# A change to a kernel

A Trainium2 kernel in Tile for eight cores. Each change is traced through the code before it is run; then its result is given, and at the end why.

## The reference

~~~python
import numpy as np
import jax
import jax.numpy as jnp
def _softmax(x, axis=-1):
    return jax.nn.softmax(x, axis=axis)
def _gelu(x):
    return jax.nn.gelu(x, approximate=True)
def _silu(x):
    return jax.nn.silu(x)
def _sigmoid(x):
    return jax.nn.sigmoid(x)
def _layernorm(x, axis=-1, eps=1e-05):
    m = jnp.mean(x, axis=axis, keepdims=True)
    v = jnp.var(x, axis=axis, keepdims=True)
    return (x - m) / jnp.sqrt(v + eps)
def _scatter_add(tgt, idx, src, axis=0):
    return tgt.at[idx].add(src)
def _segment_sum(src, seg, n):
    return jax.ops.segment_sum(src, seg, n)
kernel_name = 'mk_macaron_d1_jaxref_r8_82bf64'
def setup_float32(seed: int=0):
    np.random.seed(seed)
    _w = jnp.asarray
    def _L0_attn_setup():
        import jax, jax.numpy as jnp
        import numpy as np
        GAMMA = 0.96875
        H = 128
        B = 4
        L = 256
        key = jax.random.key(0)
        k0, k1, k2, k3, k4 = jax.random.split(key, 5)
        x = jax.random.normal(k0, (B, L, H), dtype=jnp.float32)
        weight_q = jax.random.normal(k1, (H, H), dtype=jnp.float32) / H
        weight_k = jax.random.normal(k2, (H, H), dtype=jnp.float32) / H
        weight_v = jax.random.normal(k3, (H, H), dtype=jnp.float32) / H
        theta = jax.random.normal(k4, (H,), dtype=jnp.float32) / H
        return {'x': x, 'weight_q': weight_q, 'weight_k': weight_k, 'weight_v': weight_v, 'theta': theta}
    _L0_attn_in = _L0_attn_setup()
    def _L0_ffn_setup():
        import jax, jax.numpy as jnp
        import numpy as np
        B, S, D, H, E, F, K = (2, 128, 128, 16, 8, 512, 2)
        EPS = 1e-05
        def _layernorm(x, g, b):
            mu = jnp.mean(x, axis=-1, keepdims=True)
            var = jnp.mean(jnp.square(x - mu), axis=-1, keepdims=True)
            return (x - mu) * jax.lax.rsqrt(var + EPS) * g + b
        key = jax.random.key(0)
        ks = jax.random.split(key, 12)
        w = lambda k, shape: jax.random.normal(k, shape, dtype=jnp.float32) * 0.02
        return {'x': jax.random.normal(ks[0], (B, S, D), dtype=jnp.float32), 'ln1_g': jnp.ones((D,), jnp.float32), 'ln1_b': jnp.zeros((D,), jnp.float32), 'ln2_g': jnp.ones((D,), jnp.float32), 'ln2_b': jnp.zeros((D,), jnp.float32), 'Wq': w(ks[1], (D, D)), 'Wk': w(ks[2], (D, D)), 'Wv': w(ks[3], (D, D)), 'Wo': w(ks[4], (D, D)), 'Wg': w(ks[5], (D, E)), 'W1': w(ks[6], (E, D, F)), 'b1': jnp.zeros((E, F), jnp.float32), 'W2': w(ks[7], (E, F, D)), 'b2': jnp.zeros((E, D), jnp.float32)}
    _L0_ffn_in = _L0_ffn_setup()
    _d = {'L0_attn_x': _L0_attn_in['x'], 'L0_attn_weight_q': _L0_attn_in['weight_q'], 'L0_attn_weight_k': _L0_attn_in['weight_k'], 'L0_attn_weight_v': _L0_attn_in['weight_v'], 'L0_attn_theta': _L0_attn_in['theta'], 'L0_ffn_ln1_g': _L0_ffn_in['ln1_g'], 'L0_ffn_ln1_b': _L0_ffn_in['ln1_b'], 'L0_ffn_ln2_g': _L0_ffn_in['ln2_g'], 'L0_ffn_ln2_b': _L0_ffn_in['ln2_b'], 'L0_ffn_Wq': _L0_ffn_in['Wq'], 'L0_ffn_Wk': _L0_ffn_in['Wk'], 'L0_ffn_Wv': _L0_ffn_in['Wv'], 'L0_ffn_Wo': _L0_ffn_in['Wo'], 'L0_ffn_Wg': _L0_ffn_in['Wg'], 'L0_ffn_W1': _L0_ffn_in['W1'], 'L0_ffn_b1': _L0_ffn_in['b1'], 'L0_ffn_W2': _L0_ffn_in['W2'], 'L0_ffn_b2': _L0_ffn_in['b2']}
    _x0 = _d['L0_attn_x']
    _d['L0_attn_x'] = jax.random.normal(jax.random.fold_in(jax.random.key(0), 1), (4, 1024, 128), dtype=_x0.dtype)
    del _x0
    return _d
def reference_float32(L0_attn_x, L0_attn_weight_q, L0_attn_weight_k, L0_attn_weight_v, L0_attn_theta, L0_ffn_ln1_g, L0_ffn_ln1_b, L0_ffn_ln2_g, L0_ffn_ln2_b, L0_ffn_Wq, L0_ffn_Wk, L0_ffn_Wv, L0_ffn_Wo, L0_ffn_Wg, L0_ffn_W1, L0_ffn_b1, L0_ffn_W2, L0_ffn_b2):
    def _L0_attn_ref(x, weight_q, weight_k, weight_v, theta):
        import jax, jax.numpy as jnp
        import numpy as np
        GAMMA = 0.96875
        H = 128
        B = 4
        L = 256
        Bb, Ll, Hh = x.shape
        dt = x.dtype
        seq = jnp.arange(1, Ll + 1, dtype=dt)
        zero = jnp.asarray(0.0, dtype=dt)
        thetas = jnp.exp(zero * seq[:, None] * theta[None, :])
        theta_conj = thetas
        q = jnp.matmul(x, weight_q) * thetas[None]
        k = jnp.matmul(x, weight_k) * theta_conj[None]
        v = jnp.matmul(x, weight_v)
        n = jnp.arange(Ll)
        diff = n[:, None] - n[None, :]
        D = jnp.where(diff >= 0, jnp.asarray(GAMMA, dt) ** diff.astype(dt), jnp.zeros((), dt))
        scores = jnp.einsum('bid,bjd->bij', q, k) * D[None]
        return jnp.einsum('bij,bjd->bid', scores, v)
    def _L0_ffn_ref(x, ln1_g, ln1_b, ln2_g, ln2_b, Wq, Wk, Wv, Wo, Wg, W1, b1, W2, b2):
        import jax, jax.numpy as jnp
        import numpy as np
        B, S, D, H, E, F, K = (2, 128, 128, 16, 8, 512, 2)
        EPS = 1e-05
        def _layernorm(x, g, b):
            mu = jnp.mean(x, axis=-1, keepdims=True)
            var = jnp.mean(jnp.square(x - mu), axis=-1, keepdims=True)
            return (x - mu) * jax.lax.rsqrt(var + EPS) * g + b
        Bb, Ss, Dd = x.shape
        Dh = Dd // H
        h = _layernorm(x, ln1_g, ln1_b)
        q = (h @ Wq).reshape(Bb, Ss, H, Dh)
        k = (h @ Wk).reshape(Bb, Ss, H, Dh)
        v = (h @ Wv).reshape(Bb, Ss, H, Dh)
        scores = jnp.einsum('bqhd,bkhd->bhqk', q, k) / jnp.sqrt(jnp.float32(Dh))
        attn = jax.nn.softmax(scores, axis=-1)
        ctx = jnp.einsum('bhqk,bkhd->bqhd', attn, v).reshape(Bb, Ss, Dd)
        x = x + ctx @ Wo
        m = _layernorm(x, ln2_g, ln2_b)
        xt = m.reshape(-1, Dd)
        T = xt.shape[0]
        probs = jax.nn.softmax(xt @ Wg, axis=-1)
        wts, idx = jax.lax.top_k(probs, K)
        wts = wts / jnp.sum(wts, axis=-1, keepdims=True)
        h1 = jax.nn.gelu(jnp.einsum('td,edf->etf', xt, W1) + b1[:, None, :])
        ye = jnp.einsum('etf,efd->etd', h1, W2) + b2[:, None, :]
        sel = ye[idx, jnp.arange(T)[:, None], :]
        moe_out = jnp.sum(wts[..., None] * sel, axis=1).reshape(Bb, Ss, Dd)
        return x + moe_out
    x = L0_attn_x
    x = x + 0.5 * _L0_ffn_ref(_layernorm(x, axis=-1), L0_ffn_ln1_g, L0_ffn_ln1_b, L0_ffn_ln2_g, L0_ffn_ln2_b, L0_ffn_Wq, L0_ffn_Wk, L0_ffn_Wv, L0_ffn_Wo, L0_ffn_Wg, L0_ffn_W1, L0_ffn_b1, L0_ffn_W2, L0_ffn_b2)
    x = x + _L0_attn_ref(_layernorm(x, axis=-1), L0_attn_weight_q, L0_attn_weight_k, L0_attn_weight_v, L0_attn_theta)
    x = x + 0.5 * _L0_ffn_ref(_layernorm(x, axis=-1), L0_ffn_ln1_g, L0_ffn_ln1_b, L0_ffn_ln2_g, L0_ffn_ln2_b, L0_ffn_Wq, L0_ffn_Wk, L0_ffn_Wv, L0_ffn_Wo, L0_ffn_Wg, L0_ffn_W1, L0_ffn_b1, L0_ffn_W2, L0_ffn_b2)
    return x
_drawn_inputs = setup_float32
def setup_float32(seed=0):
    import zlib
    import numpy as np
    out = dict(_drawn_inputs(seed))
    spreads = {'L0_ffn_ln1_g': (1.0, 0.6),
     'L0_ffn_ln1_b': (0.0, 0.8),
     'L0_ffn_ln2_g': (1.0, 0.6),
     'L0_ffn_ln2_b': (0.0, 0.737),
     'L0_ffn_b1': (0.0, 0.799),
     'L0_ffn_b2': (0.0, 0.444)}
    factors = {'L0_ffn_Wq': 8.0, 'L0_ffn_Wk': 8.0, 'L0_ffn_Wv': 8.0, 'L0_ffn_Wo': 8.0, 'L0_ffn_W1': 3.011}
    for name, (base, spread) in spreads.items():
        noise = np.random.default_rng([zlib.crc32(name.encode()), seed]).standard_normal(out[name].shape)
        drawn = base * np.exp(spread * noise) if base else spread * noise
        out[name] = jnp.asarray(drawn.astype(out[name].dtype))
    for name, factor in factors.items():
        out[name] = (out[name] * factor).astype(out[name].dtype)
    return out
def setup_inputs():
    return {k: jnp.asarray(v).astype(jnp.bfloat16) for k, v in setup_float32(0).items()}
def reference(**inputs):
    out = reference_float32(**{k: v.astype(jnp.float32) for k, v in inputs.items()})
    return jax.tree.map(lambda v: v.astype(jnp.bfloat16), out)
~~~

## The kernel

This version passes the check below.

~~~python
import contextlib
import numpy as np
import concourse.bass as bass
from concourse import mybir
F32 = mybir.dt.float32
FR = mybir.dt.float32r
BF = mybir.dt.bfloat16
I32 = mybir.dt.int32
AF = mybir.ActivationFunctionType
ALU = mybir.AluOpType
AX = mybir.AxisListType
ET = mybir.EngineType
PSUM = bass.MemoryType.PSUM
EPS = 1e-5
GAMMA = 0.96875
SHIFT = 40.0
RL_LO, RL_HI = 1e-36, 1e30
NE = 8
def input_shard_spec():
    return {"L0_attn_x": (("core_a", "core_b"), None, None)}
def _consts():
    p = np.arange(128)
    i256 = np.concatenate([2 * p, 2 * p + 1])
    ident = np.eye(128)
    esel = (p[:, None] == (32 * np.arange(4)[None, :] + 8)).astype(np.float64)
    dk = []
    for tk in range(2):
        diff = i256[None, :] - (2 * p + tk)[:, None]
        dk.append(np.where(diff >= 0, GAMMA ** np.maximum(diff, 0).astype(np.float64), 0.0))
    grow = np.broadcast_to((GAMMA ** (i256 + 1.0))[None, :], (128, 256))
    aug = (p % 32 == 16).astype(np.float64)[:, None]
    slot = [((p % 32) // 8 == k).astype(np.float64)[:, None] * 8.0 ** -0.5 for k in range(2)]
    e127 = (p == 127).astype(np.float64)[:, None]
    one = np.ones((128, 1))
    cols = [-SHIFT * aug, aug, e127, 1 - e127, -e127, -0.5 * one, one, 0 * one,
            GAMMA ** (255.0 - 2 * p)[:, None], GAMMA ** (254.0 - 2 * p)[:, None], EPS * EPS * one] + slot
    c0 = np.concatenate([ident] + cols + [esel], axis=1)
    c1 = np.concatenate(dk + [grow], axis=1)
    coef = np.zeros((2, 128, 3))
    coef[0, :] = [0.0, 1.0, 0.0]
    coef[1, :] = [1.0, GAMMA ** 512.0, 1.0]
    return c0.astype(np.float32), c1.astype(np.float32), coef.astype(np.float32)
class Serial:
    dry, sem, n = False, None, 0
    def __init__(self):
        self.sbuf, self.psum = {}, {}
class Eng:
    def __init__(self, engine, serial, alt=None):
        self.engine, self.serial, self.alt = engine, serial, alt or engine
    def __getattr__(self, name):
        ser = self.serial
        engine = self.engine if ser.sem is None else self.alt
        fn = getattr(engine, name)
        if ser.dry:
            return lambda *args, **kw: None
        if ser.sem is None:
            return fn
        def call(*args, **kw):
            if name in ("matmul", "transpose"):
                engine.wait_ge(ser.sem, ser.n)
                fn(*args, **kw).then_inc(ser.sem, 1)
            else:
                fn(*args, **kw)._wait_ge(ser.sem, ser.n).then_inc(ser.sem, 1)
            ser.n += 1
        return call
class Pool:
    def __init__(self, pool, own, serial):
        self.pool, self.own, self.serial = pool, own, serial
    def tile(self, shape, dtype, tag, name, **kw):
        ser = self.serial
        if not ser.dry and ser.sem is None:
            return self.pool.tile(shape, dtype, tag=tag, name=name, **kw)
        if self.own is None:
            base = ser.psum.get("S" if tag == "S" else "pv")
            if base is None:
                return _Any()
            n = int(np.prod(shape[1:]))
            ax = ["a%d" % i for i in range(len(shape) - 1)]
            return base[0:shape[0], 0:n].rearrange("p (%s) -> p %s" % (" ".join(ax), " ".join(ax)), **dict(zip(ax[1:], shape[2:])))
        if tag not in ser.sbuf:
            ser.sbuf[tag] = self.own.tile(shape, dtype, name="fb_" + tag)
        return ser.sbuf[tag]
class _Any:
    def __getitem__(self, key):
        return self
    def rearrange(self, *args, **kw):
        return self
class Pipe:
    def __init__(self):
        self.step, self.seq, self.pend, self.done, self.light = 0, 0, [], set(), set()
    def later(self, delta, fn, light=False):
        self.seq += 1
        light |= fn in self.light
        self.pend.append((self.step + delta, self.seq, fn, light))
    def pop(self, limit):
        rdy = min((x for x in self.pend if x[0] <= limit), default=None)
        if rdy is None:
            return False
        self.pend.remove(rdy)
        rdy[2]()
        return rdy
    def slot(self):
        heavy = False
        while True:
            rdy = min((x for x in self.pend if x[0] <= self.step), default=None)
            if rdy is None or (heavy and not rdy[3]):
                return
            heavy |= not rdy[3]
            self.pop(self.step)
    def need(self, *keys):
        while not self.done.issuperset(keys):
            self.pop(min(x[0] for x in self.pend))
    def due(self):
        while self.pop(self.step):
            pass
    def flush(self):
        while self.pend:
            self.step = max(self.step, min(x[0] for x in self.pend))
            self.due()
    def run(self, items, tail=None):
        n = len(items)
        def front(ix):
            ix = [items[i] for i in ix if i < n]
            for h in range(2):
                for it in ix:
                    it.front(h)
            for it in ix:
                it.act()
        front([0])
        front([1])
        self.due()
        self.step += 0.1
        front([2])
        for i in range(1, n, 2):
            front([i + 2, i + 3])
            self.slot()
            if tail and i == n - 1:
                tail[0]()
            ix = [items[i - 1], items[i]]
            for h in range(2):
                for it in ix:
                    it.back(h)
            for it in ix:
                it.end()
            self.step += 2
            if tail and i == n - 1:
                break
            while self.pop(self.step - 2):
                pass
            self.slot()
        if tail:
            tail[1]()
def kernel(tc, ins, outs):
    nc = tc.nc
    serial = Serial()
    V, S, G, T = (Eng(e, serial) for e in (nc.vector, nc.scalar, nc.gpsimd, nc.tensor))
    W = Eng(nc.vector, serial, nc.gpsimd)
    c0_np, c1_np, coef_np = _consts()
    c0_d = nc.inline_tensor(c0_np, name="c0d")
    c1_d = nc.inline_tensor(c1_np, name="c1d")
    coef_d = nc.inline_tensor(coef_np, name="coefd")
    groups = [list(range(8))]
    I = {k[3:]: v for k, v in ins.items()}
    def mm(*args, **kw):
        T.matmul(*args, **kw)
    with contextlib.ExitStack() as st:
        cp = st.enter_context(tc.tile_pool(name="cp", bufs=1))
        wk = Pool(st.enter_context(tc.tile_pool(name="wk", bufs=2)), cp, serial)
        ps = Pool(st.enter_context(tc.tile_pool(name="ps", bufs=1, space=PSUM)), None, serial)
        st.enter_context(tc.manual_schedule(engines={ET.PE, ET.Activation, ET.DVE}))
        def misc(shape, dtype=F32, name="mi"):
            if not moe_phase[0]:
                return ps.tile(shape, dtype, tag="misc", name=name)
            if serial.dry:
                return _Any()
            if moe_phase[1] is None:
                moe_phase[1] = ps.tile([128, 1024], F32, tag="S", bufs=3, name="mx")
            moe_phase[2] ^= 1
            ap = moe_phase[1][:, 512 * moe_phase[2]:512 * moe_phase[2] + 512]
            if dtype != F32:
                ap = ap.bitcast(dtype)
            n = int(np.prod(shape[1:]))
            ax = ["a%d" % i for i in range(len(shape) - 1)]
            return ap[0:shape[0], 0:n].rearrange("p (%s) -> p %s" % (" ".join(ax), " ".join(ax)), **dict(zip(ax[1:], shape[2:])))
        moe_phase = [False, None, 0]
        wn = {}
        def load_w(e, n):
            wn[n] = cp.tile([128, 128], BF, name="w_" + n)
            e.dma_start(out=wn[n][:], in_=I[n][:, :])
        c0 = cp.tile([128, 145], F32, name="c0")
        nc.scalar.dma_start(out=c0[:], in_=c0_d[:])
        load_w(nc.scalar, "ffn_Wk")
        load_w(nc.scalar, "ffn_Wq")
        pid = nc.sync.partition_id()
        own = pid % 2
        oth = 1 - own
        xin = [cp.tile([128, 2, 128], BF, name=f"xin{c}") for c in range(4)]
        for c in range(4):
            o = (own, oth)[c // 2]
            nc.sync.dma_start(out=xin[c][:], in_=I["attn_x"][0, bass.ds(o * 256 + 512 * (c % 2), 256), :].rearrange("(p t) d -> p t d", t=2))
        load_w(nc.scalar, "ffn_Wv")
        S.preload_act_table_set("natural_log_exp_and_others")
        vecs = cp.tile([4, 128], BF, name="vecs")
        for i, n in enumerate(("ffn_ln1_g", "ffn_ln1_b", "ffn_ln2_g", "ffn_ln2_b")):
            G.dma_start(out=vecs[i:i + 1, :], in_=I[n][None, :])
        idf = c0[:, 0:128]
        qb, kb, e127, m127, ne127, mhalf, onec, zero = (c0[:, 128 + i:129 + i] for i in range(8))
        gv2 = c0[:, 136:138]
        eps2c = c0[:, 138:139]
        qm = [c0[:, 139 + k:140 + k] for k in range(2)]
        w1 = cp.tile([128, NE, 512], BF, name="w1")
        w2 = cp.tile([128, NE * 4, 128], BF, name="w2")
        w1v = I["ffn_W1"].rearrange("e d f -> d e f")
        w2v = I["ffn_W2"].rearrange("e (c f) d -> f (e c) d", f=128)
        for e in range(0, NE, 2):
            nc.sync.dma_start(out=w1[:, e:e + 2, :], in_=w1v[:, e:e + 2, :])
        c1 = cp.tile([128, 768], F32, name="c1")
        nc.sync.dma_start(out=c1[:], in_=c1_d[:])
        DK = c1[:, 0:512]
        grow = c1[:, 512:768]
        wop = cp.tile([128, 4, 128], BF, name="wop")
        wg = cp.tile([128, 8], BF, name="wg")
        nc.sync.dma_start(out=wg[:], in_=I["ffn_Wg"][:, :])
        b2 = cp.tile([8, 128], BF, name="b2")
        nc.sync.dma_start(out=b2[:], in_=I["ffn_b2"][:, :])
        for e in range(0, NE, 2):
            nc.sync.dma_start(out=w2[:, 4 * e:4 * e + 8, :], in_=w2v[:, 4 * e:4 * e + 8, :])
        for n in ("attn_weight_q", "attn_weight_k", "attn_weight_v"):
            load_w(nc.sync, n)
        coef = cp.tile([128, 3], F32, name="coef")
        nc.sync.dma_start(out=coef[:], in_=coef_d[bass.ds(own, 1), :, :].rearrange("o p f -> p (o f)"))
        wqp = cp.tile([128, 2, 4, 32], FR, name="wqp")
        wkp = cp.tile([128, 2, 4, 32], FR, name="wkp")
        wvr = cp.tile([128, 128], FR, name="wvr")
        esel = cp.tile([128, 4], FR, name="esel")
        idr = cp.tile([128, 128], FR, name="idr")
        idb = cp.tile([128, 128], BF, name="idb")
        zb = cp.tile([128, 1], BF, name="zb")
        V.memset(zb[:], 0.0)
        vecT = cp.tile([128, 4], F32, name="vecT")
        g1, bb1, g2, bb2 = (vecT[:, i:i + 1] for i in range(4))
        vaug = [cp.tile([128, 2, 16, 32], BF, name=f"vaug{c}") for c in range(4)]
        for c in range(4):
            G.memset(vaug[c][:], 0.0)
            G.memset(vaug[c][:, :, :, 8:9], 1.0)
        G.memset(wop[:], 0.0)
        wov = I["ffn_Wo"].rearrange("(g hh d) n -> hh d g n", g=4, hh=4)
        for hh in range(4):
            nc.sync.dma_start(out=wop[32 * hh:32 * hh + 8, :, :], in_=wov[hh])
        KT = [cp.tile([128, 2, 256], FR, name=f"KT{c}") for c in range(4)]
        QT = [[cp.tile([128, 2, 256], FR, name=f"QT{c}{k}") for k in range(2)] for c in range(2)]
        w1p = cp.tile([128, NE, 512], FR, name="w1p")
        wgp = cp.tile([128, 8], FR, name="wgp")
        pt_ = cp.tile([128, 128], BF, name="pmat")
        amat = cp.tile([128, 128], BF, name="amat")
        b1 = cp.tile([128, NE, 512], BF, name="b1")
        def b1_load():
            G.memset(b1[:], 0.0)
            nc.sync.dma_start(out=b1[127:128, :, :], in_=I["ffn_b1"][None, :, :])
        def stats(x, tag):
            bst = wk.tile([128, 2, 6], F32, tag="bst" + tag, name="bst")
            mv = wk.tile([128, 2, 2], F32, tag="mv" + tag, name="mv")
            for t in range(2):
                V.bn_stats(bst[:, t, :], x[:, t, :])
            for t in range(2):
                V.bn_aggr(mv[:, t, :], bst[:, t, :])
            return mv
        def rstd(mv, tag, forms):
            n = 2 * len(forms)
            vv = wk.tile([128, n], F32, tag="vv" + tag, name="vv")
            r = wk.tile([128, n], F32, tag="r" + tag, name="r")
            for k, (a, b) in enumerate(forms):
                W.tensor_scalar(vv[:, 2 * k:2 * k + 2], mv[:, :, 1], a, b, ALU.mult, ALU.add)
            G.tensor_tensor(r[:], vv[:], mhalf.broadcast_to([128, n]), op=ALU.pow)
            return r
        ONE, TWO = (1.0, EPS), (1.0 + EPS, EPS * EPS)
        def normalize(dst, x, mv, r, eng=None):
            for t in range(2):
                (eng or W).tensor_scalar(dst[:, t, :], x[:, t, :], mv[:, t, 0:1], r[:, t:t + 1], ALU.subtract, ALU.mult)
        def transp(n, fp):
            p = misc([128, 256], n.dtype, "pT")
            for t in range(2):
                T.transpose(p[:, 128 * t:128 * t + 128], n[:, t, :], idf if fp else idb[:])
            return p
        def exchange(src, dst, pat):
            with tc.collective(replica_groups=groups, shared_outs=[dst], sems=1) as cc:
                inc = cc.remote_dma_broadcast_einops(dst, src, remote_sem=cc.sems[0], repeat=pat)
                cc.wait_inc(cc.sems[0], inc, acquire=[dst])
        def proj_k(c):
            pipe.done.add(("k", c))
            p = misc([128, 2, 256], name="pk")
            for d in range(2):
                mm(p[:, d, :], wkp[:, d].rearrange("p j e -> p (j e)"), hT[c][:], start=True, stop=True)
            V.tensor_scalar(KT[c][:].rearrange("p d q -> p (d q)"), p[:].rearrange("p d q -> p (d q)"), kb, None, ALU.add)
        def proj_q(c):
            pipe.done.add(("q", c))
            p = misc([128, 2, 256], name="pq")
            for d in range(2):
                mm(p[:, d, :], wqp[:, d].rearrange("p j e -> p (j e)"), hT[c][:], start=True, stop=True)
            for k in range(2):
                V.tensor_scalar(QT[c][k][:].rearrange("p d q -> p (d q)"), p[:].rearrange("p d q -> p (d q)"), qm[k], qb, ALU.mult, ALU.add)
        def kq_first():
            pipe.done.update((("k", 0), ("q", 0)))
            pk = misc([128, 2, 256], name="pk0")
            pq = ps.tile([128, 2, 256], F32, tag="S", bufs=3, name="pq0")
            for d in range(2):
                for p, wp in ((pk, wkp), (pq, wqp)):
                    mm(p[:, d, :], wp[:, d].rearrange("p j e -> p (j e)"), hT[0][:], start=True, stop=True)
            V.tensor_scalar(KT[0][:].rearrange("p d q -> p (d q)"), pk[:].rearrange("p d q -> p (d q)"), kb, None, ALU.add)
            for d in range(2):
                S.activation(QT[0][0][:, d, :], pq[:, d, :], AF.Identity, bias=qb, scale=qm[0])
            kq["q"] = pq
        kq = {}
        def kq_second():
            V.tensor_scalar(QT[0][1][:].rearrange("p d q -> p (d q)"), kq["q"][:].rearrange("p d q -> p (d q)"), qm[1], qb, ALU.mult, ALU.add)
        def proj_v(c):
            pipe.done.add(("v", c))
            p = misc([128, 2, 128], name="pv_")
            for t in range(2):
                mm(p[:, t, :], hT[c][:, 128 * t:128 * t + 128], wvr[:], start=(t == 0), stop=True, skip_group_check=True)
            V.tensor_copy(vaug[c][:, :, :, 0:8], p[:].rearrange("p t (h d) -> p t h d", d=8))
        pipe = Pipe()
        def lam(f, *a):
            return lambda: f(*a)
        def at(steps, fns):
            for d, f in zip(steps, fns):
                pipe.later(d, f)
        class FFN:
            def __init__(self, f):
                self.f = f
                t = lambda n, shape, dt, **k: [wk.tile(shape, dt, tag=f"{n}{c}", name=f"{n}{f}{c}", **k) for c in range(2)]
                self.acc = t("acc", [128, 2, 128], F32)
                self.mT = t("mT", [128, 256], FR, bufs=1)
                self.w = t("w", [128, 2, 8], F32)
                self.cx = t("cx", [128, 4, 256], BF, bufs=1)
                self.rr = wk.tile([128, 8, 8], F32, tag="rr", name=f"rr{f}")
                self.u = {}
        class Att:
            def __init__(self, F, c, g, ch, hp, first, last, fresh, final, safe):
                self.__dict__.update(locals())
            def front(self, h):
                if not self.safe:
                    pipe.need(("k", self.ch), ("q", self.c))
                if h == 0:
                    self.sp = ps.tile([128, 2, 2, 256], F32, tag="S", bufs=3, name="sp")
                for j in range(2):
                    r = 32 * (2 * self.hp + j)
                    d, k = self.g // 2, self.g % 2
                    mm(self.sp[:, j, h, :], KT[self.ch][r:r + 17, d, 128 * h:128 * h + 128], QT[self.c][k][r:r + 17, d, :],
                       start=True, stop=True)
            def act(self):
                self.pt = wk.tile([128, 2, 2, 256], BF, tag="pt", bufs=5, name="pt")
                S.activation(self.pt[:], self.sp[:], AF.Exp)
            def back(self, h):
                F, g = self.F, self.g
                if not self.safe:
                    pipe.need(("v", self.ch))
                if self.first and h == 0 and self.hp == 0:
                    F.pv = ps.tile([128, 256], F32, tag="pv", name="pv")
                for j in range(2):
                    hd = 2 * self.hp + j
                    mm(F.pv[32 * hd:32 * hd + 32, :], vaug[self.ch][:, h, 4 * g + hd, :], self.pt[:, j, h, :],
                       start=(self.first and h == 0), stop=(self.last and h == 1), skip_group_check=True)
            def end(self):
                if not (self.last and self.hp == 1):
                    return
                F, g, c, key = self.F, self.g, self.c, (self.c, self.g)
                prev = F.u.get(key)
                u = wk.tile([128, 256], FR if self.final else F32, tag="u" if self.final else f"up{g}", bufs=3 if self.final else 2, name="u")
                if self.fresh:
                    V.tensor_copy(u[:], F.pv[:])
                else:
                    V.tensor_tensor(u[:], F.pv[:], prev[:], op=ALU.add)
                F.u[key] = u
                if not self.final:
                    return
                n = {}
                def norm1():
                    lp = misc([128, 2, 4], name="lT")
                    for t in range(2):
                        mm(lp[:, t, :], u[:, 128 * t:128 * t + 128], esel[:], start=(t == 0), stop=True, skip_group_check=True)
                    rT = n["rT"] = wk.tile([128, 2, 4, 32], FR, tag="rT", name="rT")
                    k = 4 * c + g
                    rr = F.rr[:, k, :] if not self.safe else wk.tile([128, 8], F32, tag="rrs", name="rrs")[:]
                    V.reciprocal(rr, lp[:].rearrange("p t h -> p (t h)"))
                    W.tensor_copy(rT[:].rearrange("p t h d -> p (t h) d"), rr.unsqueeze(2).broadcast_to([128, 8, 32]))
                def norm2():
                    rl = misc([128, 2, 128], name="rl")
                    for t in range(2):
                        mm(rl[:, t, :], n["rT"][:, t].rearrange("p h d -> p (h d)"), idr[:], start=(t == 0), stop=True, skip_group_check=True)
                    V.tensor_tensor(F.cx[c][:, g, :], u[:], rl[:].rearrange("p t q -> p (t q)"), op=ALU.mult)
                if self.safe:
                    norm1()
                    norm2()
                    if g == 3:
                        for f in post(F, c)[:7 if c == 0 else 5]:
                            f()
                    return
                if c == 1 and g == 3:
                    p1, p1n, p2, p3, p3b, p4, p5 = post(F, c)
                    f1, f2, f3 = check_flag(F)
                    at((2, 3, 4, 5, 5.5, 6.5, 7.5, 8, 8.5, 8.6, 15, 15.5), [norm1, norm2, p1, p1n, f1, p2, f2, p3, p3b, f3, p4, p5])
                    return
                at((3.9, 6 if self.first and self.last else 4), [norm1, norm2])
                if g == 3:
                    at((8, 9, 13, 15, 16, 17, 21), post(F, c))
        def att_items(F, passes, safe=False):
            items = []
            for c, chs, fresh, final in passes:
                for g in range(4):
                    for k, ch in enumerate(chs):
                        for hp in range(2):
                            items.append(Att(F, c, g, ch, hp, k == 0, k == len(chs) - 1, fresh, final, safe))
            return items
        class Moe:
            def __init__(self, F, c, e):
                self.__dict__.update(locals())
            def front(self, sp=None):
                if sp is None:
                    self.sp = ps.tile([128, 4, 256], F32, tag="S", bufs=3, name="hp")
                    self.h1 = wk.tile([128, 4, 256], BF, tag="h1", bufs=4, name="h1")
                for q in range(4):
                    mm((sp or self.sp)[:, q, :], w1p[:, self.e, 128 * q:128 * q + 128], self.F.mT[self.c][:], start=True, stop=True)
            def act(self, sp=None):
                S.activation(self.h1[:], (sp or self.sp)[:], AF.Gelu_apprx_tanh)
            def back(self):
                y = ps.tile([128, 256], F32, tag=("pv", "misc")[self.e % 2], name="y")
                for q in range(4):
                    for t in range(2):
                        mm(y[:, 128 * t:128 * t + 128], self.h1[:, q, 128 * t:128 * t + 128], w2[:, 4 * self.e + q, :],
                           start=(q == 0 and t == 0), stop=(q == 3), skip_group_check=True)
                acc, w = self.F.acc[self.c], self.F.w[self.c]
                out = self.F.yo[self.c] if self.F.f == 1 and self.e == NE - 1 else acc
                for t in range(2):
                    V.scalar_tensor_tensor(out[:, t, :], y[:, 128 * t:128 * t + 128], w[:, t, self.e:self.e + 1], acc[:, t, :], op0=ALU.mult, op1=ALU.add)
        def moe_items(F):
            items = [Moe(F, c, e) for c in range(2) for e in range(NE)]
            def go(k):
                moe_phase[0] = True
                items[k].front()
                items[k].act()
            return items, (lam(go, 0), lam(go, 1))
        def moe(F, items):
            for i, it in enumerate(items):
                if i == NE:
                    for e in range(NE):
                        mm(misc([128, 512], name="warm"), idb[:], w1[:, e, :], start=True, stop=True)
                    fallback(F, items[NE], items[NE + 1])
                    items[NE + 1].act()
                    F.after_first()
                if i + 2 < len(items):
                    items[i + 2].front()
                    if i + 2 != NE + 1:
                        items[i + 2].act()
                if i + 3 == len(items) and F.f == 0:
                    S.preload_act_table_set("exp_and_others")
                pipe.due()
                it.back()
                pipe.step += 0.5
                pipe.due()
                pipe.step += 0.5
            pipe.flush()
            moe_phase[:] = [False, None, 0]
        def post(F, c):
            s = {}
            def p1():
                wo = misc([128, 2, 128], name="wo")
                for g in range(4):
                    for t in range(2):
                        mm(wo[:, t, :], F.cx[c][:, g, 128 * t:128 * t + 128], wop[:, g, :],
                           start=(g == 0 and t == 0), stop=(g == 3), skip_group_check=True)
                x2 = s["x2"] = wk.tile([128, 2, 128], F32, tag="x2", name="x2")
                V.tensor_tensor(x2[:], F.x1[c][:], wo[:], op=ALU.add)
                mv = stats(x2, "p")
                r = rstd(mv, "p", [ONE])
                s["n"] = wk.tile([128, 2, 128], F32, tag="np", name="np")
                s["ln"] = (s["n"], x2, mv, r)
                V.scalar_tensor_tensor(F.acc[c][:].rearrange("p t d -> p (t d)"), x2[:].rearrange("p t d -> p (t d)"), 0.5,
                                       F.x[c].rearrange("p t d -> p (t d)"), op0=ALU.mult, op1=ALU.add)
            def p1n():
                normalize(*s["ln"])
            def p2():
                p = transp(s["n"], True)
                V.tensor_scalar(F.mT[c][:], p[:], m127, e127, ALU.mult, ALU.add)
            def p3():
                lp = misc([128, 2, 8], name="lp")
                for t in range(2):
                    mm(lp[:, t, :], F.mT[c][:, 128 * t:128 * t + 128], wgp[:], start=(t == 0), stop=True, skip_group_check=True)
                lg = wk.tile([128, 2, 8], F32, tag="lg", name="lg")
                V.tensor_copy(lg[:], lp[:])
                top = wk.tile([128, 2, 8], F32, tag="top", name="top")
                for t in range(2):
                    V.max(top[:, t, :], lg[:, t, :])
                sm = wk.tile([128, 2], F32, tag="sm", name="sm")
                W.tensor_tensor(sm[:], top[:, :, 0], top[:, :, 1], op=ALU.add)
                z = wk.tile([128, 2, 8], F32, tag="z", name="z")
                msk = wk.tile([128, 2, 8], F32, tag="msk", name="msk")
                for t in range(2):
                    W.tensor_scalar(z[:, t, :], lg[:, t, :], 2.0, sm[:, t:t + 1], ALU.mult, ALU.subtract)
                    W.tensor_scalar(msk[:, t, :], lg[:, t, :], top[:, t, 1:2], 0.25, ALU.is_ge, ALU.mult)
                s["z"] = z, msk
            def p3b():
                z, msk = s["z"]
                S.activation(z[:], z[:], AF.Tanh, scale=0.5)
                V.scalar_tensor_tensor(F.w[c][:], z[:], 1.0, msk[:], op0=ALU.add, op1=ALU.mult)
            def p4():
                p = misc([8, 256], name="pw")
                for t in range(2):
                    T.transpose(p[:, 128 * t:128 * t + 128], F.w[c][:, t, :], idf)
                wT = s["wT"] = wk.tile([8, 256], BF, tag="wT", name="wT")
                V.tensor_copy(wT[:], p[:])
            def p5():
                p = misc([128, 2, 128], name="pb")
                for t in range(2):
                    mm(p[:, t, :], s["wT"][:, 128 * t:128 * t + 128], b2[:], start=(t == 0), stop=True, skip_group_check=True)
                V.tensor_tensor(F.acc[c][:], F.acc[c][:], p[:], op=ALU.add)
            pipe.light.update((p1n, p3b))
            return [p1, p1n, p2, p3, p3b, p4, p5]
        def check_flag(F):
            ok = wk.tile([128, 128], F32, tag="ok", name="ok")
            def f1():
                rr = F.rr[:].rearrange("p a b -> p (a b)")
                V.tensor_scalar(ok[:, 0:64], rr, RL_HI, None, ALU.is_le)
                V.tensor_scalar(ok[:, 64:128], rr, RL_LO, None, ALU.is_ge)
            def f2():
                p = misc([1, 128], name="okp")
                mm(p[:], onec, ok[:], start=True, stop=True)
                tot = wk.tile([1, 1], F32, tag="tot", name="tot")
                V.tensor_reduce(tot[:], p[:], axis=AX.X, op=ALU.add)
                F.fl = wk.tile([1, 1], I32, tag="fl", name="fl")
                V.tensor_scalar(F.fl[:], tot[:], 16383.5, None, ALU.is_lt)
            def f3():
                F.rv = nc.values_load(F.fl[0:1, 0:1], min_val=0, max_val=1)
                tc.mark_branch_hint_location(f"safe{F.f}", F.rv, [ET.PE, ET.DVE, ET.Activation])
            return f1, f2, f3
        def fallback(F, last, nxt):
            def body():
                mt = wk.tile([128, 128], F32, tag="mt", name="mt")
                mx = wk.tile([128, 4], F32, tag="mx", name="mx")
                W.memset(mt[:], 0.0)
                for c in range(2):
                    for g in range(4):
                        d, k = g // 2, g % 2
                        for t in range(2):
                            for j in range(4):
                                r = 32 * j
                                sp = ps.tile([128, 2, 2, 256], F32, tag="S", bufs=3, name="spx")
                                for ch in range(4):
                                    mm(sp[:, ch // 2, ch % 2, :], QT[c][k][r:r + 16, d, 128 * t:128 * t + 128], KT[ch][r:r + 16, d, :],
                                       start=True, stop=True)
                                V.tensor_reduce(mx[:, j:j + 1], sp[:].rearrange("p a b q -> p (a b q)"), axis=AX.X, op=ALU.max)
                            W.tensor_scalar(mt[:].rearrange("p (j e) -> p e j", e=32)[:, 16], mx[:], -1.0, SHIFT, ALU.mult, ALU.add)
                            p = misc([128, 128], name="pmt")
                            T.transpose(p[:], mt[:], idf)
                            q = QT[c][k][:, d, 128 * t:128 * t + 128]
                            V.tensor_tensor(q, q, p[:], op=ALU.add)
                for c in range(2):
                    for it in att_items(F, [(c, (0, 1, 2, 3), True, True)], safe=True):
                        it.front(0)
                        it.front(1)
                        it.act()
                        it.back(0)
                        it.back(1)
                        it.end()
                for e in range(NE):
                    it = Moe(F, 0, e)
                    it.front()
                    it.act()
                    it.back()
                sp = ps.tile([128, 4, 256], F32, tag="S", bufs=3, name="hp")
                last.front(sp)
                last.act(sp)
                nxt.front(nxt.sp)
            serial.dry, serial.psum = True, {}
            body()
            serial.dry = False
            with tc.If(F.rv > 0, preferred_fallthrough_block=True, label=f"safe{F.f}"):
                serial.psum = {"S": ps.tile([128, 1024], F32, tag="S", bufs=3, name="fbS"), "pv": ps.tile([128, 256], F32, tag="pv", name="fbP")}
                sem = tc.alloc_semaphore(f"fallback{F.f}")
                with tc.tile_critical(name=f"true_max{F.f}"):
                    serial.sem, serial.n = sem, 0
                    body()
                    serial.sem = None
        hT = [cp.tile([128, 256], FR, name=f"hT{c}") for c in range(4)]
        F0 = FFN(0)
        F0.x = [xin[c][:] for c in range(2)]
        F0.x1 = [cp.tile([128, 2, 128], F32, name=f"x1_{c}") for c in range(2)]
        nin = [cp.tile([128, 2, 128], F32, name=f"nin{c}") for c in range(4)]
        mvs = [None] * 4
        def tr_in(c):
            p = transp(nin[c], True)
            V.tensor_scalar(hT[c][:], p[:], g1, bb1, ALU.mult, ALU.add)
        for dst in (wkp, wqp):
            V.tensor_copy(dst[:].rearrange("p g h d -> p (g h d)"), zb[:].broadcast_to([128, 256]))
        mvs[0] = stats(xin[0], "i0")
        ra = cp.tile([128, 2], F32, name="ra")
        S.activation(ra[:], mvs[0][:, :, 1], AF.Ln, bias=eps2c, scale=1.0 + EPS)
        S.activation(ra[:], ra[:], AF.Exp, scale=-0.5)
        S.preload_act_table_set("exp_and_others")
        for dst, n in ((wkp, "ffn_Wk"), (wqp, "ffn_Wq")):
            for d in range(2):
                V.tensor_copy(dst[:, d, :, 0:16].rearrange("p j (s e) -> p s j e", s=2),
                              wn[n][:].rearrange("p (d s j e) -> d p s j e", d=2, s=2, j=4)[d])
        V.tensor_copy(idb[:], idf)
        vp = misc([128, 4], BF, "vp")
        T.transpose(vp[:], vecs[:], idb[0:4, 0:4])
        normalize(nin[0], xin[0], mvs[0], ra)
        V.tensor_copy(vecT[:], vp[:])
        tr_in(0)
        V.tensor_copy(wvr[:], wn["ffn_Wv"][:])
        mvs[1] = stats(xin[1], "i1")
        rb = [None] * 4
        rb[1] = rstd(mvs[1], "i1", [TWO])
        kq_first()
        kq_second()
        def ln23():
            for c in (2, 3):
                mvs[c] = stats(xin[c], f"i{c}")
                rb[c] = rstd(mvs[c], f"i{c}", [TWO])
        def norm_in(c):
            normalize(nin[c], xin[c], mvs[c], rb[c])
        def x1_a():
            rb[0] = [rstd(mvs[c], f"x{c}", [ONE]) for c in range(2)]
            V.tensor_copy(esel[:], c0[:, 141:145])
            V.tensor_copy(idr[:], idf)
        def x1_b(c):
            normalize(F0.x1[c], xin[c], mvs[c], rb[0][c], G)
        def both(*fs):
            def go():
                for f in fs:
                    f()
            return go
        at((0, 0.1, 1, 3, 4.2, 6.2, 8.2, 10.2, 12.2, 14.2, 16.2, 18.2),
           (both(lam(proj_v, 0), lam(norm_in, 1)), lam(tr_in, 1), lam(proj_k, 1), lam(proj_v, 1), lam(tr_in, 2), lam(proj_k, 2), lam(tr_in, 3),
            lam(proj_k, 3), lam(proj_v, 2), lam(proj_v, 3), lam(proj_q, 1), lambda: w_prep0()))
        for d, f in ((1.5, ln23), (4, lam(norm_in, 2)), (6.2, both(lam(norm_in, 3), b1_load)), (13, x1_a), (14, both(lam(x1_b, 0), lam(x1_b, 1)))):
            pipe.later(d, f, True)
        def w_prep0():
            s = wk.tile([128, 1], F32, tag="ng", name="ng")
            V.tensor_tensor(s[:], g2, ne127, op=ALU.mult)
            V.tensor_scalar(pt_[:], idb[:], g2, s[:, 0:1], ALU.mult, ALU.add)
            V.tensor_copy(pt_[:, 127:128], bb2)
            p = misc([128, 8], name="pg")
            mm(p[:], pt_[:], wg[:], start=True, stop=True)
            V.tensor_copy(wgp[:], p[:])
        def w_prep(e):
            p = misc([128, 512], name="pw1")
            mm(p[:], pt_[:], w1[:, e, :], start=True, stop=True)
            V.tensor_tensor(w1p[:, e, :], p[:], b1[:, e, :], op=ALU.add)
        aT = {}
        def a_prep():
            p = misc([128, 2, 128], BF, "pa")
            for k, n in enumerate(("attn_weight_q", "attn_weight_k")):
                T.transpose(p[:, k, :], wn[n][:], idb[:])
            aT[0] = cp.tile([128, 2, 128], BF, name="aT")
            V.tensor_copy(aT[0][:], p[:])
        def a_prep2():
            p = misc([128, 128], name="pa2")
            mm(p[:], aT[0][:, 0, :], aT[0][:, 1, :], start=True, stop=True)
            V.tensor_copy(amat[:], p[:])
        at([23.9, 27.9, 31.9, 35.9, 39.9, 53.9, 55.9, 59.9, 48, 61.9], [lam(w_prep, e) for e in range(NE)] + [a_prep, a_prep2])
        items, tail = moe_items(F0)
        pipe.run(att_items(F0, [(0, (0,), True, False), (0, (1,), False, False), (0, (2, 3), False, True), (1, (0, 1, 2, 3), True, True)]), tail)
        pidv = V.partition_id()
        pa, pb = pidv // 2, 1 - pidv % 2
        def partner(all_):
            return all_[:].rearrange("p (a b) f -> p a b f", b=2)[:, bass.ds(pa, 1), bass.ds(pb, 1), :].rearrange("p a b f -> p (a b f)")
        F1 = FFN(1)
        F1.x = [None, None]
        F1.yo = [cp.tile([128, 2, 128], BF, name=f"yo{c}") for c in range(2)]
        F1.x1 = [cp.tile([128, 2, 128], F32, name=f"x1b_{c}") for c in range(2)]
        R = [{}, {}]
        def retention(c):
            s = R[c]
            acc = F0.acc[c]
            def r1():
                mv = stats(acc, "r")
                s["r"] = (acc, mv, rstd(mv, "r", [ONE]))
            def r1n():
                s["n"] = wk.tile([128, 2, 128], BF, tag="rn", name="rn")
                normalize(s["n"], *s["r"])
            def r2():
                p = transp(s["n"], False)
                s["nT"] = wk.tile([128, 256], BF, tag="nT", name="nT")
                V.tensor_copy(s["nT"][:], p[:])
            def r3():
                p = misc([128, 2, 128], name="vps")
                for t in range(2):
                    mm(p[:, t, :], s["nT"][:, 128 * t:128 * t + 128], wn["attn_weight_v"][:], start=(t == 0), stop=True, skip_group_check=True)
                vd = s["vd"] = wk.tile([128, 2, 128], BF, tag="vd", name="vd")
                V.tensor_tensor(vd[:], p[:], gv2.unsqueeze(2).broadcast_to([128, 2, 128]), op=ALU.mult)
                vt = s["vt"] = wk.tile([128, 2, 128], BF, tag="vt", name="vt")
                V.tensor_copy(vt[:], p[:])
            def r4():
                p = misc([128, 128], name="nps")
                for t in range(2):
                    mm(p[:], s["n"][:, t, :], s["vd"][:, t, :], start=(t == 0), stop=(t == 1))
                nst = s["nst"] = cp.tile([128, 128], BF, name=f"nst{c}")
                V.tensor_copy(nst[:], p[:])
                s["nall"] = cp.tile([128, 8, 128], BF, name=f"nall{c}")
                exchange(nst[:], s["nall"][:], "R p f -> S p R f")
            def r5():
                p = misc([128, 256], name="qps")
                mm(p[:], amat[:], s["nT"][:], start=True, stop=True)
                s["qT"] = wk.tile([128, 256], BF, tag="qT", name="qT")
                s["qd"] = wk.tile([128, 256], BF, tag="qd", name="qd")
                V.tensor_copy(s["qT"][:], p[:])
                G.tensor_tensor(s["qd"][:], s["qT"][:], grow, op=ALU.mult)
            def r6():
                p = misc([128, 2, 256], name="sps")
                for t in range(2):
                    mm(p[:, t, :], s["nT"][:, 128 * t:128 * t + 128], s["qT"][:], start=True, stop=True)
                s["sd"] = wk.tile([128, 512], BF, tag="sd", name="sd")
                V.tensor_tensor(s["sd"][:], p[:].rearrange("p t q -> p (t q)"), DK, op=ALU.mult)
            def r7d():
                ss = s["ss"] = wk.tile([128, 128], BF, tag="ss", name="ss")
                if c == 1:
                    V.scalar_tensor_tensor(ss[:], partner(s["nall"]), coef[:, 2:3], R[0]["past"][:], op0=ALU.mult, op1=ALU.add)
                    return
                nr = s["nr"] = cp.tile([128, 128], BF, name="nr")
                V.tensor_copy(nr[:], partner(s["nall"]))
                V.tensor_scalar(ss[:], nr[:], coef[:, 0:1], None, ALU.mult)
            def past():
                a = s["past"] = cp.tile([128, 128], F32, name="past")
                G.tensor_scalar(a[:], s["nr"][:], coef[:, 1:2], None, ALU.mult)
                b = wk.tile([128, 128], F32, tag="pastb", name="pastb")
                G.tensor_scalar(b[:], s["nst"][:], GAMMA ** 256, None, ALU.mult)
                G.tensor_tensor(a[:], a[:], b[:], op=ALU.add)
            def r7():
                ss = s["ss"]
                p = misc([128, 2, 128], name="rps")
                for tq in range(2):
                    for tk in range(2):
                        mm(p[:, tq, :], s["sd"][:, 256 * tk + 128 * tq:256 * tk + 128 * tq + 128], s["vt"][:, tk, :],
                           start=(tq == 0 and tk == 0), stop=False, skip_group_check=True)
                for tq in range(2):
                    mm(p[:, tq, :], s["qd"][:, 128 * tq:128 * tq + 128], ss[:], start=False, stop=True, skip_group_check=True)
                xB = s["xB"] = cp.tile([128, 2, 128], F32, name=f"xB{c}")
                V.tensor_tensor(xB[:], acc[:], p[:], op=ALU.add)
                F1.x[c] = xB[:]
                mv = stats(xB, "h")
                s["h"] = (xB, mv, rstd(mv, "h", [TWO]))
            def r7n():
                xB, mv, r = s["h"]
                s["n2"] = wk.tile([128, 2, 128], F32, tag="n2", name="n2")
                normalize(s["n2"], xB, mv, r)
            def r8():
                p = transp(s["n2"], True)
                V.tensor_scalar(hT[c][:], p[:], g1, bb1, ALU.mult, ALU.add)
                s["hall"] = cp.tile([128, 8, 256], FR, name=f"hall{c}")
                exchange(hT[c][:], s["hall"][:], "R p f -> S p R f")
            def x1():
                xB, mv, r = s["h"]
                normalize(F1.x1[c], xB, mv, rstd(mv, "h1", [ONE]), G)
                if c == 0:
                    past()
            return [r1, r1n, r2, r3, r5, r4, r6, r7d, r7, r7n, r8, x1]
        def partner_h(c):
            V.tensor_copy(hT[2 + c][:], partner(R[c]["hall"]))
        def ret_a():
            pipe.done.clear()
            ret = retention(0)
            ret[0]()
            ret[1]()
            at((0, 1, 1.5, 2, 2.5, 3.5, 4, 4.5, 5.4), ret[2:-1])
            at((6, 8.5, 8.6), (kq_first, ret_b[0], kq_second))
            pipe.later(20, ret[-1])
        F0.after_first = ret_a
        ret_b = retention(1)
        moe(F0, items)
        r1n, r2, r3, r5, r4, r6, r7d, r7, r7n, r8, x1 = ret_b[1:]
        at((0, 0.1, 1, 2, 2.5, 3, 4.5, 5, 6.5, 10, 11, 12, 17, 20, 26),
           (both(lam(proj_v, 0), r1n), r2, lam(proj_k, 2), r3, r5, r4, r6, lam(proj_v, 2), r7, r8, lam(proj_k, 1), lam(proj_v, 1),
            lam(proj_k, 3), lam(proj_v, 3), lam(proj_q, 1)))
        for d, f in ((0.1, lam(partner_h, 0)), (5.5, r7d), (9, r7n), (15, lam(partner_h, 1)), (18, x1)):
            pipe.later(d, f, True)
        items, tail = moe_items(F1)
        pipe.run(att_items(F1, [(0, (0,), True, False), (0, (2,), False, False), (0, (1,), False, False), (0, (3,), False, True),
                                (1, (0, 1, 2, 3), True, True)]), tail)
        ov = outs[0].rearrange("b (c h p t) d -> c h p b (t d)", c=2, h=2, t=2)
        def output(c):
            yall = cp.tile([128, 8, 256], BF, name=f"yall{c}")
            exchange(F1.yo[c][:].rearrange("p t d -> p (t d)"), yall[:], "R p f -> S p R f")
            for h in range(2):
                nc.sync.dma_start(out=ov[c, h], in_=yall[:].rearrange("p (b h) f -> h p b f", h=2)[h])
        F1.after_first = lam(output, 0)
        moe(F1, items)
        output(1)
~~~

## The check

Each version is built for the chip and then run in the instruction-level simulator with its race detector on. The run must end, and the outputs must be finite and agree with the reference within bounds. A version can fail by a data race, a semaphore race, a deadlock, NaN or inf, wrong values, a read of memory that it has not written, or a refusal by the build. The simulator fills memory that was never written with NaN and refuses most reads of bytes that still belong to an earlier tile. Tile gives a tile its slot at its first write; tiles of one tag take their slots in the order in which the code first writes them, while other ready work may be reordered; a deadlock over slots is found when the kernel is built.

## Change 1, to the kernel above

~~~diff
--- before.py
+++ after.py
@@ -399,7 +399,7 @@
                 if c == 1 and g == 3:
                     p1, p1n, p2, p3, p3b, p4, p5 = post(F, c)
                     f1, f2, f3 = check_flag(F)
-                    at((2, 3, 4, 5, 5.5, 6.5, 7.5, 8, 8.5, 8.6, 15, 15.5), [norm1, norm2, p1, p1n, f1, p2, f2, p3, p3b, f3, p4, p5])
+                    at((2, 3, 4, 5, 5.5, 6.5, 7.5, 8, 8.5, 8.6, 15, 18), [norm1, norm2, p1, p1n, f1, p2, f2, p3, p3b, f3, p4, p5])
                     return
                 at((3.9, 6 if self.first and self.last else 4), [norm1, norm2])
                 if g == 3:
@@ -508,7 +508,7 @@
                 for t in range(2):
                     T.transpose(p[:, 128 * t:128 * t + 128], F.w[c][:, t, :], idf)
                 wT = s["wT"] = wk.tile([8, 256], BF, tag="wT", name="wT")
-                V.tensor_copy(wT[:], p[:])
+                (S.copy(wT[:], p[:]) if c == 1 else V.tensor_copy(wT[:], p[:]))
             def p5():
                 p = misc([128, 2, 128], name="pb")
                 for t in range(2):
@@ -690,7 +690,7 @@
                 vd = s["vd"] = wk.tile([128, 2, 128], BF, tag="vd", name="vd")
                 V.tensor_tensor(vd[:], p[:], gv2.unsqueeze(2).broadcast_to([128, 2, 128]), op=ALU.mult)
                 vt = s["vt"] = wk.tile([128, 2, 128], BF, tag="vt", name="vt")
-                V.tensor_copy(vt[:], p[:])
+                (S.copy(vt[:], p[:]) if c == 0 else V.tensor_copy(vt[:], p[:]))
             def r4():
                 p = misc([128, 128], name="nps")
                 for t in range(2):
~~~

### Trace

1. Hunks in order.
 - Hunk 1, `FFN` chunk c=1, g=3: the last delay in `at(...)`, p5's, goes from 15.5 to 18. Touched through p5: a `misc` half of the "mx" tile, `s["wT"]`, `F.acc[1]`.
 - Hunk 2, p4: for c=1 the PSUM [8,256] to `wT` (BF) copy moves from V to S.
 - Hunk 3, r3: for retention chunk 0 the PSUM [128,2,128] to `vt` (BF) copy moves from V to S.

2. Hunk 2, legality. Source is F32 PSUM, destination is BF in SBUF. The Trainium skill's PSUM page lets ScalarE read PSUM at any dtype, and the narrow-write trap concerns only writes into PSUM. Is the activation table right? At i=13 `S.preload_act_table_set("exp_and_others")` is issued (F0 only), then p4 runs. The Trainium skill's ScalarE page says copy is filler in every set, so either set serves. The last Gelu, items[15], was issued at i=13 just above the preload, so it keeps its table.

3. Hunk 2 in the fallback: does the S path get recorded in the serial body? `post(F, c)[:7 if c == 0 else 5]` stops at p3b for c=1, so p4 runs there only for c=0, through V. `wT` is written by S and read by p5's matmul on PE; both accesses are tile accesses that receive their semaphores. Closed.

4. Hunk 3: V reads `p` for `vd`, then S reads the same bank for `vt`. Could the two readers collide? The PSUM page says two engines on one bank × quadrant collide, reads against reads included. `manual_schedule` fixes engine order, but dependencies between engines on a tile's bank are still generated, so the pair is serialized. `vt` has two readers, the r7 matmuls, long after. r3 for c=0 falls at ret_a's step + 1.5, after the fallback block, so it is not inside the If.

5. Hunk 1, by hand. Let s be `pipe.step` when the last `it.end()` calls `at`. `pipe.run` then does `self.step += 2` and breaks, then `tail[1]()`. So `moe` iteration i starts at s+2+i, calls `pipe.due()`, then `it.back()`, adds 0.5, calls due, adds 0.5.
 - i=0: step s+2, norm1 runs.
 - i=7: step s+9, f3 (8.6) has run, before the fallback at i=8. Unchanged.
 - i=13: step s+15, p4 runs. The old p5 at s+15.5 ran right after that iteration's back.
 - i=15: due at s+17, `it.back()`, due at s+17.5, then step s+18. The loop is over.
 So p5 at s+18 never becomes due inside the loop; `pipe.flush()` runs it after items[15].back. `pipe.need`, which could pop early, is called only from Att items, none of which run here.

6. Does that hurt F0? Every back of F0 adds into `acc`, and p5 adds into the same tile; addition order is free. The next reader is `ret_b[0]` (r1 of chunk 1), queued by ret_a at s+10 with delay 8.5, hence s+18.5. Flush takes the smallest key first: p5 at 18, then r1 at 18.5. The bias is present. Closed for F0.

7. Does it hurt F1? In `Moe.back`: `out = self.F.yo[self.c] if self.F.f == 1 and self.e == NE - 1 else acc`. Item 15 is c=1, e=7, so at i=15 V writes `yo[1] = y*w + acc[1]`. p5, later in flush, does `V.tensor_tensor(F.acc[c][:], F.acc[c][:], p[:], op=ALU.add)`: into `acc[1]`, which nobody reads again. `output(1)` broadcasts `F1.yo[1]`. The `b2` term is lost for chunk 1 of every core, half of all tokens.

8. Size of the loss. `b2` is drawn with spread 0.444. `msk` carries 0.25 and `(tanh+1)` over the two chosen experts sums to 2, so the weights sum to 0.5. The missing term is about 0.15 to 0.2 per element, against outputs of order one to a few. That is well over bf16 rounding.

9. Can anything stop the run earlier? p5 in flush uses the existing "mx" tile, still under `moe_phase[0]` True; the phase is reset only after the flush. For F0, `kq_first` at s+16 takes an "S" slot beside "mx" and hp15; hp14's Gelu was issued at i=12, so its slot frees. No wait cycle appears, and the accesses stay ordered by tile dependencies.

10. Weighing: hunks 2 and 3 close. Hunk 1 drops the second-layer expert bias from chunk 1 on every schedule, since program order on V fixes it. The forecast is a finished run with finite but wrong outputs.

Verdict before the run: it gives wrong values (chance of passing: 4 in 100).

### Result

The version gave wrong values.

~~~text
AssertionError: relative error 2.212548e-02 > 2e-2
assert 0.022125477061161674 < 0.02
~~~

## Trying a fix

Step 7 found this fault: relative error 2.212548e-02 against 2e-2 is the `b2` term missing from `yo[1]`, set off by p5's delay of 18. A repair through p5's delay must run p5 before items[15].back; 16.5 keeps it later than 15.5.

~~~diff
--- before.py
+++ after.py
@@ -400,5 +400,5 @@
                     p1, p1n, p2, p3, p3b, p4, p5 = post(F, c)
                     f1, f2, f3 = check_flag(F)
-                    at((2, 3, 4, 5, 5.5, 6.5, 7.5, 8, 8.5, 8.6, 15, 18), [norm1, norm2, p1, p1n, f1, p2, f2, p3, p3b, f3, p4, p5])
+                    at((2, 3, 4, 5, 5.5, 6.5, 7.5, 8, 8.5, 8.6, 15, 16.5), [norm1, norm2, p1, p1n, f1, p2, f2, p3, p3b, f3, p4, p5])
                     return
                 at((3.9, 6 if self.first and self.last else 4), [norm1, norm2])
~~~

At 16.5, p5 runs after items[14].back; even if float rounding misses that call, the due at s+17 still precedes items[15].back. In F0 it now follows `kq_first` at s+16, but takes the other half of "mx" and stays before r1 at 18.5. Its matmul waits for ScalarE's copy behind the Gelu of items[15], whose front is already issued on PE, so no cycle forms. Both ScalarE copies stay; the remaining risk is a second, hidden error. Chance of passing: 94 in 100.

The patched version passed the check.

The run confirms that the values agree once p5 comes before items[15].back; the patched version was not run on a chip. The patch cures the fault. It gives up part of the delay: p5 moves from 15.5 to 16.5 instead of 18. Both ScalarE copies stay and passed together with the new delay, though no run tested either alone. The printed code shows no other place that needs mending.

## Why change 1 failed

The deciding rule is that `yo[1]` is formed in items[15].back from `acc[1]` as it then stands, so p5 has to come before that call in layer 1. It comes from the choice of `out` in `Moe.back`. The original 15.5 was protected, since p5 ran just after items[13].back. This is program order in the code, so a chip would compute the same incomplete sum (not run).

The trace in hindsight. The forecast was right. Steps 5 and 7 decided it. Step 4 is false at "r3 for c=0 falls at ret_a's step + 1.5": `ret[2:-1]` pairs r2 with 0, r3 with 1 and r5 with 1.5; the point that it lies outside the If survives. Step 4's "`vt` has two readers" is also false: r7's loops over `tq` and `tk` issue four matmuls that read it, though all come after the copy. Step 5's "none of which run here" is false too: at i=8 `fallback` runs Att items, but with `safe=True` they skip `pipe.need`, so the point that nothing pops p5 early survives. Step 8's output scale, "order one to a few", was a guess, and "well over bf16 rounding" did not mean well over the bound, which the error passed only thinly. The results settle that both the failing and the patched version built and ran to the comparison, as step 9 expected of the former.

To carry over. When the delay of a queued accumulation is raised, recount the step at which it runs against every last consumer of the accumulator, separately for each layer: here layer 1's last expert writes to `yo` instead of `acc`, which closes the sum before the flush.
